# A change to a kernel

A Trainium2 kernel in raw Bass for eight cores. Each change is traced through the code before it is run; then its result is given, and at the end why.

## The inputs

From the reference program:

~~~python
kernel_name = 'mk_cond_resid_d2_seqx_r2_c8b920'
_drawn_inputs = setup_inputs
def setup_inputs(seed: int=0):
    np.random.seed(seed)
    _w = jnp.asarray
    def _rec_inputs():
        import jax
        import jax.numpy as jnp
        _rk = jax.random.key(seed)
        x = 7.22e-05 + 1 * jax.random.normal(jax.random.fold_in(_rk, 1), (8, 512, 1024), jnp.float32)
        _lenS = 512 - jax.random.randint(jax.random.fold_in(_rk, 7), (8,), 0, max(1, 512 // 4) + 1, jnp.int32)
        _lenS2 = 512 - jax.random.randint(jax.random.fold_in(_rk, 8), (8,), 0, max(1, 512 // 4) + 1, jnp.int32)
        cond_2048 = jax.random.bernoulli(jax.random.fold_in(_rk, 11), 0.5063, (8, 1024)).astype(jnp.float32)
        return (x, cond_2048)
    x, cond_2048 = _rec_inputs()
    def _L0_cond_setup():
        import jax, jax.numpy as jnp
        import numpy as np
        NH = 8
        NEG = -1e+30
        key = jax.random.key(seed)
        k1, k2, k3, k4 = jax.random.split(key, 4)
        B, D, T = (4, 512, 1024)
        x = jax.random.normal(k1, (B, D, T), dtype=jnp.float32)
        mask = jax.random.randint(k2, (B, T), 0, 2).astype(jnp.float32)
        lim = float(np.sqrt(6.0 / (D + D)))
        Wq = jax.random.uniform(k3, (D, D), dtype=jnp.float32, minval=-lim, maxval=lim)
        Wo = jax.random.uniform(k4, (D, D), dtype=jnp.float32, minval=-lim, maxval=lim)
        return {'x': x, 'mask': mask, 'Wq': Wq, 'Wo': Wo}
    _L0_cond_all = _L0_cond_setup()
    _L0_cond_in = {k: v for k, v in _L0_cond_all.items() if k in ('Wq', 'Wo')}
    del _L0_cond_all
    def _L1_cond_setup():
        import jax, jax.numpy as jnp
        import numpy as np
        key = jax.random.key(seed)
        k1, k2 = jax.random.split(key)
        B, T, C, K = (4, 2048, 1024, 4)
        x = jax.random.normal(k1, (B, T, C), dtype=jnp.float32)
        w = jax.random.normal(k2, (K, 1, C), dtype=jnp.float32) * 0.1
        return {'x': x, 'w': w}
    _L1_cond_all = _L1_cond_setup()
    _L1_cond_in = {k: v for k, v in _L1_cond_all.items() if k in ()}
    del _L1_cond_all
    return {'x': x, 'cond_2048': cond_2048, 'L0_cond_Wq': _L0_cond_in['Wq'], 'L0_cond_Wo': _L0_cond_in['Wo']}
def setup_inputs(seed=0):
    import zlib
    import numpy as np
    out = dict(_drawn_inputs(seed))
    spreads = {}
    factors = {}
    for name, (base, spread) in spreads.items():
        noise = np.random.default_rng([zlib.crc32(name.encode()), seed]).standard_normal(out[name].shape)
        drawn = base * np.exp(spread * noise) if base else spread * noise
        out[name] = jnp.asarray(drawn.astype(out[name].dtype))
    for name, factor in factors.items():
        out[name] = (out[name] * factor).astype(out[name].dtype)
    return out
~~~

## The kernel

This version passes the check below. Parts that the changes do not touch are left out, as marked.

~~~python
from contextlib import ExitStack
import concourse.bass as bass
from concourse import mybir
F32, F32R, F16, I32 = mybir.dt.float32, mybir.dt.float32r, mybir.dt.float16, mybir.dt.int32
ALU, ACT, AX = mybir.AluOpType, mybir.ActivationFunctionType, mybir.AxisListType
CORES, D, T, HEADS, TAPS = 8, 512, 1024, 8, 8
P = 128
DK = D // HEADS
DC = D // P
PAIRS = HEADS // 2
TT = T // P
SCALE = DK ** -0.5
NEG = -1e30
PAD = TAPS - 1
ROW = PAD + D + TAPS
BANK = 512
SHORT = 576
NT = 5
UNITS = NT * PAIRS
WIDE, HALF = NT * P, SHORT // 2
VALUE_TILES = (0, 1, 2), (3, 4)
X_PAIR, O_BANK, N_BANK, FIFTH = 4, 6, 7, BANK - P
# ... lines 23 to 41 stand in the diff
MEAN_BANK = 6
LAG = 2
DEN_STEP = 2
SHIFT_SPOT = 1, 1
FULL_CONV_STEPS = (2,) * 8
PRODUCT_BUFFERS = 3
FULL_VECTOR_SPOTS = (PAIRS + 1, 0, 1), (PAIRS + 2, 0, 0), (PAIRS + 2, 4, 1)
S0, S1, X0, X1, O, N = SLOTS = range(6)
class Memory:
    pass
class Plan:
    def __init__(self, blocks):
# ... lines 54 to 56 left out
        self.units = [(qb, p) for qb in range(len(blocks)) for p in range(PAIRS)]
        self.n_p, self.n_s = 3, 2
        nt, units = self.nt, range(len(self.units))
        self.use, self.count, self.turn = {}, [0] * len(SLOTS), 0
        for i in range(nt):
            self._add(("T", i), (S0, S1, X0, X1)[i % 4])
        for key in self.opening():
# ... lines 64 to 67 left out
        self.beside = self._beside()
# ... lines 69 to 91 left out
    def _add(self, key, slot=None):
        if key[0] in ("DEN", "RB", "MB"):
# ... lines 94 to 104 left out
    def pieces(self, u):
        heads = [(0, 1)] if u < 2 else [(0,), (1,)]
# ... lines 107 to 111 left out
    def opening(self):
        maxima, following = ([("M", u, piece) for piece in self.pieces(u)] for u in range(2))
# ... lines 114 to 119 left out
    def _beside(self):
        nt, units = self.nt, range(len(self.units))
        beside = {(u, i, late): [] for u in units for i in range(nt) for late in range(2)}
# ... lines 123 to 138 left out
    def maxima_spots(self, u):
        nt, at = self.nt, u - 2
        before = [(at - 1, nt - 1, 1)] if at > 0 else []
        return before + [(at, i, late) for i in range(nt - 2) for late in range(2)]
    def side(self, u, i):
# ... lines 144 to 172 left out
def wait(eng, sem, value):
    if value > 0:
        eng.wait_ge(sem, value)
# ... lines 176 to 204 left out
def take_indices(nc, dve, m, group, found):
    first, end = GROUPS[group]
    dve.wait_ge(m.found, group + 1)
    return nc.vector.tensor_copy(m.token_at[:, first:end], found[:, first:end])
def setup_pool(nc, pool, m):
# ... lines 210 to 215 left out
    nc.gpsimd.memset(m.ident[:], 0.0).then_inc(m.blank, 1)
# ... lines 217 to 220 left out
    nc.gpsimd.memset(m.xg[:, :, 0:PAD], 0.0).then_inc(m.shapes_ready, 1)
# ... lines 222 to 238 left out
        last = nc.tensor.matmul(m.mean_sums[:, c:c + 1], m.mean_row[:, c * P:(c + 1) * P], m.ones[:, 0:1],
                                start=True, stop=True)
# ... lines 241 to 256 left out
        last = nc.tensor.matmul(pos[:, j + 1:TT + 1], m.ones_h[:], m.mask_wide[:, j:j + 1].to_broadcast([P, TT - j]),
                                start=False, stop=True, skip_group_check=True)
# ... lines 259 to 265 left out
def setup_scalar(nc, act, m):
    act.wait_ge(m.shapes_ready, 2)
    nc.scalar.activation(m.ident_r[:], m.ident[:], ACT.Copy).then_inc(m.ident_ready, 1)
    act.wait_ge(m.wq_in, 16)
    nc.scalar.activation(m.wq_hi[:], m.wq_t[:], ACT.Copy).then_inc(m.wq_high, 1)
# ... lines 271 to 319 left out
        last = nc.gpsimd.tensor_tensor(m.wo_lo[:, c, :], m.wo_t[:, c, :], f32(m.wo_hi[:, c, :]), ALU.subtract)
# ... lines 321 to 330 left out
        def sb(name, shape, dt=F32):
            return ctx.enter_context(nc.sbuf_tensor(f"{name}_general", shape, dt))
# ... lines 333 to 338 left out
        r.recip = sb("recip", [P, TT])
# ... lines 340 to 343 left out
def tensor_program(nc, pe, m, r, plan):
# ... lines 345 to 386 left out
    def maxima(u, piece):
        p, (i, a, heads) = plan.units[u][1], piece
        s = claim(("M", u, piece))
        pe.wait_ge(m.q_high, 2 * (p + 1))
        for hh in heads:
            rows = slice(hh * DK, (hh + 1) * DK)
            high = r.q_parts[rows, p, 1, :]
            last = nc.tensor.matmul(s[:, hh, 0:half] if len(heads) > 1 else first_bank(s)[:, 0:half],
                                    high[:, i * P:(i + 1) * P], high[:, a * half:(a + 1) * half], start=True, stop=True)
        filled(last, ("M", u, piece))
# ... lines 397 to 405 left out
    def scores(u, i):
# ... lines 407 to 414 left out
        for n in range(4):
            for hh in range(2):
                rows = slice(hh * DK, (hh + 1) * DK)
# ... lines 418 to 423 left out
    def context(u, i):
        qb, p = plan.units[u]
        nq = plan.blocks[qb][1] - plan.blocks[qb][0]
        if i == 0:
            claim(("O", u))
            pe.wait_ge(m.mean_taken, 1)
            if qb == 0:
                for a in range(2):
                    pe.wait_ge(m.free[plan.slot(("V", p, a))], plan.after(("V", p, a)))
        pe.wait_ge(m.free[plan.slot(("S", u, i))], plan.after(("S", u, i)))
        for hh in range(2):
            last = nc.tensor.matmul(m.psum[O][hh * DK:(hh + 1) * DK, 0:nq],
                                    r.v[:, p, i * P + hh * DK:i * P + (hh + 1) * DK],
                                    r.prob[:, (u * nt + i) % plan.n_p, hh, 0:nq], start=i == 0, stop=i == nt - 1)
        last.then_inc(m.contexts, 1)
# ... lines 439 to 447 left out
    def spread(u):
# ... lines 449 to 459 left out
    def output_rows(j, pairs):
        if pairs[0] == 0:
            claim(("W", j))
        w = bank(("W", j))
        for c in pairs:
            for n, (ct, wo) in enumerate(((r.xt_hi, m.wo_hi), (r.xt_lo, m.wo_hi), (r.xt_hi, m.wo_lo))):
                last = nc.tensor.matmul(w, ct[:, c, j * P:(j + 1) * P], wo[:, c, :],
                                        start=c == 0 and n == 0, stop=c == PAIRS - 1 and n == 2)
        if pairs[-1] == PAIRS - 1:
            filled(last, ("W", j))
# ... lines 470 to 479 left out
    def work(key):
# ... lines 481 to 509 left out
    for key in plan.opening():
        work(key)
    behind = []
# ... lines 513 to 535 left out
def scalar_program(nc, act, m, r, plan):
# ... lines 537 to 555 left out
    def shift(u, hh):
        s = ready(("SH", u, hh))
        row, n = hh * DK, len(plan.tiles(u)) * P
# ... lines 559 to 562 left out
    def probabilities(u, i):
        qb = plan.units[u][0]
        nq = plan.blocks[qb][1] - plan.blocks[qb][0]
        s = ready(("S", u, i))
        step = u * nt + i
        if step >= plan.n_p:
            act.wait_ge(m.contexts, step - plan.n_p + 1)
            act.wait_ge(m.summed, plan.summed(*divmod(step - plan.n_p, nt)))
        drained(nc.scalar.activation(r.prob[:, step % plan.n_p, :, 0:nq], s[:, :, 0:nq], ACT.Exp,
                                     bias=m.tail[:, i:i + 1], scale=SCALE), ("S", u, i))
    def raw_context(u):
# ... lines 574 to 577 left out
        nc.scalar.activation(r.raw[:, u % 2, 0:nq], m.psum[O][:, 0:nq], ACT.Copy).then_inc(m.free[O], 1)
    def high_of_context(u):
# ... lines 580 to 582 left out
        nc.scalar.activation(r.xt_hi[:, p, q0:q1], r.raw[:, u % 2, 0:q1 - q0], ACT.Copy).then_inc(m.ctx_high, 1)
    def mean_values():
        act.wait_ge(m.mean_summed, 1)
        nc.scalar.activation(m.xbar[:], m.mean_sums, ACT.Copy, scale=1.0 / T).then_inc(m.channel_mean, 1)
        act.wait_ge(m.mean_projected, 1)
        nc.scalar.activation(m.mean_hi[:], m.mean_column, ACT.Copy).then_inc(m.mean_high, 1)
    def mean_row():
        s = ready(("MB",))
        drained(nc.scalar.activation(m.mean_row[:], s, ACT.Copy), ("MB",))
    def extra(i):
        if i == 0:
            act.wait_ge(m.wq_low, DC)
            act.wait_ge(m.wo_low, 1)
            act.wait_ge(m.full[N], plan.after(("MB",)))
            act.wait_ge(m.free[N], plan.after(("MB",)))
# ... lines 598 to 601 left out
    def work(key):
        if key[0] == "SH":
            shift(*key[1:])
        elif key[0] == "V":
            copy_values(*key[1:])
        elif key[0] == "Q":
            high_of_projection(*key[1:])
        elif key[0] == "MQ":
            mean_values()
        elif key[0] == "MB":
            mean_row()
# ... lines 613 to 619 left out
    nc.scalar.activation(m.wo_hi[:], m.wo_t[:], ACT.Copy).then_inc(m.wo_high, 1)
    for key in plan.opening():
# ... lines 622 to 635 left out
def vector_program(nc, dve, m, r, plan):
# ... lines 637 to 649 left out
    def low_of_projection(p, a):
# ... lines 651 to 653 left out
        drained(nc.vector.tensor_tensor(low, s[:, 0:half], f32(high), ALU.subtract), ("Q", p, a))
# ... lines 655 to 657 left out
    def maxima(u, piece):
        i, a, heads = piece
        first = plan.tiles(u)[0]
        s = ready(("M", u, piece))
        s = s[:, :, 0:half] if len(heads) > 1 else first_bank(s)[:, 0:half].rearrange("p (o n) -> p o n", o=1)
        drained(nc.vector.tensor_reduce(r.neg_max[:, u % 2, a, heads[0]:heads[-1] + 1, i - first], s, AX.X,
                                        ALU.max, negate=True), ("M", u, piece))
        if piece == plan.pieces(u)[-1]:
            n = len(plan.tiles(u))
            for done in plan.pieces(u)[-2:]:
                dve.wait_ge(m.free[plan.slot(("M", u, done))], plan.after(("M", u, done)))
            if u > 1:
                for hh in range(2):
                    last = ("SH", u - 2, hh)
                    dve.wait_ge(m.full[plan.slot(last)], plan.after(last))
            nc.vector.tensor_tensor(r.neg_row[:, u % 2, 0:2 * n].rearrange("p (h i) -> p h i", h=2),
                                    r.neg_max[:, u % 2, 0, :, 0:n], r.neg_max[:, u % 2, 1, :, 0:n],
                                    ALU.min).then_inc(m.maxima_taken, 1)
    def reciprocals(u):
# ... lines 677 to 680 left out
        drained(nc.vector.reciprocal(r.recip[:, 0:n], s[:, 0:n]), ("DEN", u))
    def normalise(u):
        nq = plan.width(u)
        s = ready(("RB", u))
        dve.wait_ge(m.free[O], plan.after(("O", u)))
# ... lines 686 to 693 left out
    def add_attended(j):
        x, w = m.xg[:, j, PAD:PAD + D], first_bank(ready(("W", j)))
        dve.wait_ge(m.extra_added, j + 1)
        drained(nc.vector.scalar_tensor_tensor(x, w, m.valid[:, j:j + 1], x, ALU.mult, ALU.add), ("W", j))
    def conv_step(j, what):
        n = plan.conv_index[j, what]
        x, y = m.xg[:, j, PAD:PAD + D], m.y[:, j, :]
        wait(dve, m.conv, n)
        if what == "add":
            add_attended(j)
        elif what == 0:
            dve.wait_ge(m.free[plan.slot(("W", j))], plan.after(("W", j)))
# ... lines 706 to 708 left out
        else:
            tap = what - 1
            ins = nc.vector.scalar_tensor_tensor(y, m.xg[:, j, tap:tap + D],
# ... lines 712 to 721 left out
    def work(key):
        if key[0] == "DEN":
            reciprocals(key[1])
        elif key[0] == "RB":
            normalise(key[1])
        elif key[0] == "M":
            maxima(key[1], key[2])
        elif key[0] == "Q":
            low_of_projection(*key[1:])
        elif key[0] == "MQ":
            low_of_mean()
        elif key[0] == "W" and key[3] == PAIRS:
            conv_to(plan.conv_index[key[1], "add"] + 1)
# ... lines 735 to 737 left out
    take_indices(nc, dve, m, len(GROUPS) - 1, m.banks[FOUND_BANKS[-1]]).then_inc(m.indices, 1)
# ... lines 739 to 746 left out
    for key in plan.opening():
# ... lines 748 to 759 left out
def gpsimd_program(nc, pool, m, r, plan):
# ... lines 761 to 772 left out
    pool.wait_ge(m.indices, len(GROUPS))
# ... lines 774 to 776 left out
    pool.wait_ge(m.free[N], plan.after(("MB",)))
# ... lines 778 to 781 left out
    for u, (qb, _) in enumerate(plan.units):
# ... lines 783 to 802 left out
def unit(n):
    return divmod(n, PAIRS)
def joint(n):
    return n >= (NT - 1) * PAIRS
def exps_to(n):
    return 2 * (n + 1) if not joint(n) else 2 * (NT - 1) * PAIRS + n + 1 - (NT - 1) * PAIRS
class Order:
    def __init__(self):
        self.index, self.banks, self.prior = {}, {}, {}
# ... lines 812 to 850 stand in the diff
    def _probabilities(self, n):
        if joint(n):
            return [(("PA", n), (X_PAIR + n % 2,))]
        return [(("PA", n), (X_PAIR,)), (("PV", n), (X_PAIR + 1,))]
# ... lines 855 to 860 stand in the diff
        self.prior[key] = sorted({self.holder[n] for n in regions if n in self.holder})
        self.holder.update({n: key for n in regions})
    def done(self, key):
        return exps_to(key[1]) if key[0] == "S" else self.index[key] + 1
def short_memory(nc, m):
    r = Memory()
    with ExitStack() as ctx:
        def sb(name, shape, dt=F32):
            return ctx.enter_context(nc.sbuf_tensor(f"{name}_short", shape, dt))
        r.xt_hi, r.xt_lo = sb("xt_hi", [P, DC, WIDE], F32R), sb("xt_lo", [P, DC, WIDE], F32R)
# ... lines 871 to 882 stand in the diff
        r.attended_mean = sb("attended_mean", [P, DC])
        r.tap_diag = [sb("tap_diag", [P, TAPS, P], F32R)]
    return r
def late_memory(nc, m, r):
    with ExitStack() as ctx:
        def sb(name, shape, dt=F32):
            return ctx.enter_context(nc.sbuf_tensor(f"{name}_late", shape, dt))
        r.rows_hi = [sb(f"rows_hi{n}", [P, PAD + D], F32R) for n in range(len(TENSOR_TILES))]
        r.rows_lo = [sb(f"rows_lo{n}", [P, PAD + D], F32R) for n in range(len(TENSOR_TILES))]
        r.tap_diag += [sb(f"tap_diag{n}", [P, TAPS, P], F32R) for n in range(1, len(TENSOR_TILES))]
def short_tensor(nc, pe, m, r, order):
    def claim(key):
        for k in order.prior[key]:
            pe.wait_ge(m.taken[k[0]], order.done(k))
        return m.banks[order.banks[key][0]]
    def taken(key):
        pe.wait_ge(m.taken[key[0]], order.done(key))
    def made(ins, key):
        ins.then_inc(m.made[key[0]], 1)
    def turn(out, rows):
        return nc.tensor.matmul(out, rows, m.ident[:], start=True, stop=True, is_transpose=True)
# ... lines 904 to 910 left out
    def project(p, a):
        q = claim(("Q", p, a))
        cols = slice(a * HALF, (a + 1) * HALF)
        if p == 0:
            pe.wait_ge(m.t_high, 3 if a == 0 else NT)
# ... lines 916 to 926 left out
    def values(p, a):
        v = claim(("V", p, a))
        taken(("Q", p, 1))
        pe.wait_ge(m.ident_ready, 1)
        pe.wait_ge(m.blanked, 1)
        for n, i in enumerate(VALUE_TILES[a]):
            for part in (1, 0):
                last = nc.tensor.matmul(v[:, n * P:(n + 1) * P], r.q_parts[:, p, part, i * P:(i + 1) * P],
                                        m.ident_r[:], start=part == 1, stop=part == 0)
# ... lines 936 to 946 stand in the diff
        for term, (own, other) in enumerate(((1, 1), (1, 0), (0, 1))):
            for a in range(2):
                keys = slice(a * HALF, (a + 1) * HALF)
                flags = {"start": term == 0, "stop": term == 2}
                if joint(n):
                    last = nc.tensor.matmul(s[:, a, 0:HALF], r.last_queries[:, p, own, :],
                                            r.q_parts[:, p, other, keys], **flags)
                else:
                    for hh in range(2):
                        rows = slice(hh * DK, (hh + 1) * DK)
                        last = nc.tensor.matmul(m.pairs[hh][:, a, 0:HALF], r.q_parts[rows, p, own, t * P:(t + 1) * P],
                                                r.q_parts[rows, p, other, keys], **flags)
        made(last, ("S", n))
    def turn_probabilities(key):
        kind, n = key
        s = claim(key)
        hh = 1 if kind == "PV" else 0
        pe.wait_ge(m.exps, exps_to(n) if joint(n) or hh else exps_to(n) - 1)
        for i in range(NT - 1):
# ... lines 966 to 984 stand in the diff
        if t == 0:
            taken(("V", p, 1))
        taken(("PA", n))
        if not joint(n):
            taken(("PV", n))
# ... lines 990 to 1012 stand in the diff
        if pairs[-1] == PAIRS - 1:
            made(last, ("W", j))
    def convolve_part(j, part):
        turn = TENSOR_TILES.index(j)
        if part:
            pe.wait_ge(m.rows_low, turn + 1)
            rows = r.rows_lo[turn]
        else:
            claim(("C", j))
            pe.wait_ge(m.taps_spread, (turn + 1) * TAPS)
            pe.wait_ge(m.rows_high, turn + 1)
            rows = r.rows_hi[turn]
        y = m.banks[order.banks["C", j][0]]
        for tap in range(TAPS):
            last = nc.tensor.matmul(y, r.tap_diag[turn][:, tap, :], rows[:, tap:tap + D],
                                    start=part == 0 and tap == 0, stop=part == 1 and tap == TAPS - 1)
        if part:
            made(last, ("C", j))
# ... lines 1031 to 1043 left out
    def work(key):
# ... lines 1045 to 1052 left out
        elif key[0] in ("PA", "PV"):
            turn_probabilities(key)
        elif key[0] == "R":
            spread(key[1])
        elif key[0] == "O":
            context(key[1])
        elif key[0] == "MEAN":
            mean_values()
# ... lines 1061 to 1069 stand in the diff
    for key in order.opening:
        work(key)
# ... lines 1072 to 1084 stand in the diff
    output_rows(NT - 1, [3])
    convolve_part(NT - 1, 0)
    convolve_part(NT - 1, 1)
def short_scalar(nc, act, m, r, order):
    next_product = [0]
    def made(key):
        act.wait_ge(m.made[key[0]], order.done(key))
        return m.banks[order.banks[key][0]]
    def taken(ins, key):
        ins.then_inc(m.taken[key[0]], 1)
    def high_of_rows(i):
        s = made(("T", i))
        nc.scalar.activation(r.xt_hi[:, :, i * P:(i + 1) * P], s.rearrange("p (c n) -> p c n", c=DC),
                             ACT.Copy).then_inc(m.t_high, 1)
    def high_of_projection(p, a):
        s = made(("Q", p, a))
        nc.scalar.activation(r.q_parts[:, p, 1, a * HALF:(a + 1) * HALF], s[:, 0:HALF],
                             ACT.Copy).then_inc(m.q_high, 1)
    def copy_values(p, a):
        s, tiles = made(("V", p, a)), VALUE_TILES[a]
        taken(nc.scalar.activation(r.v[:, p, tiles[0] * P:(tiles[-1] + 1) * P], s[:, 0:len(tiles) * P], ACT.Copy),
              ("V", p, a))
    def probabilities(n):
        for hh in range(1 if joint(n) else 2):
            act.wait_ge(m.maxima_taken, exps_to(n) if joint(n) else exps_to(n) - 1 + hh)
            s = m.pairs[order.pair(n) + hh]
            nc.scalar.activation(r.prob[:, n % 2, hh, :].rearrange("p (a k) -> p a k", a=2), s[:, :, 0:HALF], ACT.Exp,
                                 bias=r.neg_max[:, n % 2, hh:hh + 1], scale=-1.0,
                                 accum_out=r.sums[:, n % 2, hh:hh + 1]).then_inc(m.exps, 1)
# ... lines 1114 to 1123 stand in the diff
        nq = DK if joint(n) else P
        if t > 1 and p == 0:
            act.wait_ge(m.made["W"], order.done(("W", t - 2)))
        act.wait_ge(m.normalised, n + 1)
        nc.scalar.activation(r.ctx_hi[:, t % 2, p, 0:nq], m.banks[O_BANK][:, 0:nq], ACT.Copy).then_inc(m.ctx_high, 1)
    def channel_means(half):
# ... lines 1130 to 1133 left out
    def high_of_wo(c):
        act.wait_ge(m.wo_in, 16)
        nc.scalar.activation(m.wo_hi[:, c, :], m.wo_t[:, c, :], ACT.Copy).then_inc(m.wo_high, 1)
# ... lines 1137 to 1139 left out
    def spread_tap(turn, tap):
        j = TENSOR_TILES[turn]
        act.wait_ge(m.taps_ready, 1)
        factor = m.xg[:, j, PAD + D + tap:PAD + D + tap + 1] if tap < PAD else m.last_tap[:, j:j + 1]
        nc.scalar.activation(r.tap_diag[turn][:, tap, :], m.ident[:], ACT.Copy,
                             scale=factor).then_inc(m.taps_spread, 1)
    def high_of_attended(j):
        act.wait_ge(m.taken["W"], order.done(("W", j)))
        nc.scalar.activation(r.rows_hi[TENSOR_TILES.index(j)][:], m.xg[:, j, 0:PAD + D],
                             ACT.Copy).then_inc(m.rows_high, 1)
    def product(n):
        j, tap = MADE[n]
        if n == 0:
            act.wait_ge(m.taps_ready, 1)
            act.wait_ge(m.taken["MB"], 1)
        if n >= PRODUCTS:
            act.wait_ge(m.extra_added, EXTRAS.index(MADE[n - PRODUCTS]) + 1)
        rows, factor = ((m.mean_row[:], m.invalid[:, j:j + 1]) if tap is None else
                        (m.xg[:, j, tap:tap + D], m.xg[:, j, PAD + D + tap:PAD + D + tap + 1]))
        nc.scalar.activation(r.product[:, n % PRODUCTS, :], rows, ACT.Copy, scale=factor).then_inc(m.extra_made, 1)
    def last_product(j):
        act.wait_ge(m.extra_added, EXTRAS.index((j, None)) + 1)
# ... lines 1162 to 1169 left out
    def copy_convolved(j):
        s = made(("C", j))
        taken(nc.scalar.activation(m.y[:, j, :], s, ACT.Copy), ("C", j))
    def work(key):
        if key[0] == "Q":
            high_of_projection(*key[1:])
        elif key[0] == "V":
            copy_values(*key[1:])
        elif key[0] == "MB":
            mean_row()
        elif key[0] == "PA":
            copy_turned(key)
    for i in range(NT):
        high_of_rows(i)
# ... lines 1184 to 1213 stand in the diff
def short_vector(nc, dve, m, r, order):
    next_step = [0]
    def made(key):
        dve.wait_ge(m.made[key[0]], order.done(key))
        return m.banks[order.banks[key][0]]
    def taken(ins, key):
        ins.then_inc(m.taken[key[0]], 1)
# ... lines 1221 to 1226 left out
    def low_of_projection(p, a):
        s = made(("Q", p, a))
        dve.wait_ge(m.q_high, order.done(("Q", p, a)))
        low, high = (r.q_parts[:, p, n, a * HALF:(a + 1) * HALF] for n in range(2))
        taken(nc.vector.tensor_tensor(low, s[:, 0:HALF], f32(high), ALU.subtract), ("Q", p, a))
    def last_queries(p):
        dve.wait_ge(m.taken["Q"], order.done(("Q", p, 1)))
        dve.wait_ge(m.blanked, 2)
        for hh in range(2):
            rows = slice(hh * DK, (hh + 1) * DK)
            nc.vector.tensor_copy(r.last_queries[rows, p, :, hh * DK:(hh + 1) * DK],
                                  f32(r.q_parts[rows, p, :, (NT - 1) * P:SHORT])).then_inc(m.last_ready, 1)
    def mean_through_wo(chunks):
# ... lines 1240 to 1244 left out
                                                  r.attended_mean[:, c:c + 1])
        if chunks[-1] == DC - 1:
            taken(last, ("MEAN",))
    def maxima(n, hh):
        dve.wait_ge(m.made["S"], n + 1)
        s = m.pairs[order.pair(n) + hh][:, :, 0:HALF]
# ... lines 1251 to 1265 stand in the diff
        dve.wait_ge(m.taken["R"], order.done(("R", n)))
        o = made(("O", n))
        if joint(n):
            for hh in range(2):
                rows, cols = (slice(hh * DK, (hh + 1) * DK),) * 2
                last = nc.vector.tensor_tensor(o[rows, 0:DK], o[rows, 0:DK], r.spread[rows, cols], ALU.mult)
# ... lines 1272 to 1280 left out
    def add_attended(j):
        x, w = m.xg[:, j, PAD:PAD + D], made(("W", j))
        dve.wait_ge(m.extra_added, EXTRAS.index((j, None)) + 1)
        taken(nc.vector.scalar_tensor_tensor(x, w, m.valid[:, j:j + 1], x, ALU.mult, ALU.add), ("W", j))
    def low_of_attended(j):
        turn = TENSOR_TILES.index(j)
        dve.wait_ge(m.taken["W"], order.done(("W", j)))
        dve.wait_ge(m.rows_high, turn + 1)
        nc.vector.tensor_tensor(r.rows_lo[turn][:], m.xg[:, j, 0:PAD + D], f32(r.rows_hi[turn][:]),
                                ALU.subtract).then_inc(m.rows_low, 1)
    def conv_step(j, tap):
        x, y = m.xg[:, j, PAD:PAD + D], m.y[:, j, :]
        if tap == PAD:
            if j < NT:
                dve.wait_ge(m.taken["W"], order.done(("W", j)))
            else:
                dve.wait_ge(m.extra_added, EXTRAS.index((j, None)) + 1)
            dve.wait_ge(m.taken["MB"], 1)
            dve.wait_ge(m.wo_low, DC)
            ins = nc.vector.tensor_scalar(y, x, m.last_tap[:, j:j + 1], None, ALU.mult)
        else:
            dve.wait_ge(m.conv, CONV_STEPS.index((j, tap - 1 if tap else PAD)) + 1)
            ins = nc.vector.scalar_tensor_tensor(y, m.xg[:, j, tap:tap + D],
# ... lines 1304 to 1306 left out
    def conv_to(count):
        for step in CONV_STEPS[next_step[0]:count]:
            conv_step(*step)
        next_step[0] = max(next_step[0], count)
    def work(key):
        if key[0] == "Q":
# ... lines 1313 to 1325 stand in the diff
                            ALU.mult).then_inc(m.chain, 1)
    for i in range(NT):
        low_of_rows(i)
    for key in order.opening:
# ... lines 1330 to 1344 stand in the diff
            last_queries(n - PAIRS)
        if n == TAPS_AT:
            for j in range(TT):
                dve.wait_ge(m.rows_in[j], 16)
            dve.wait_ge(m.shapes_ready, 3)
# ... lines 1350 to 1360 stand in the diff
    normalise(UNITS - 1)
    low_of_context(UNITS - 1)
    add_attended(NT - 1)
    low_of_attended(NT - 1)
    conv_to(len(CONV_STEPS))
def short_gpsimd(nc, pool, m, r, order):
# ... lines 1367 to 1369 left out
    def store(j):
        if j in TENSOR_TILES:
            pool.wait_ge(m.taken["C"], order.done(("C", j)))
        elif j in POOL_TILES:
            pool.wait_ge(m.extra_added, EXTRAS.index((j, PAD - 1)) + 1)
        else:
# ... lines 1376 to 1382 stand in the diff
        j, tap = EXTRAS[n]
        x, y = m.xg[:, j, PAD:PAD + D], m.y[:, j, :]
        if n == 0:
            pool.wait_ge(m.taken["MB"], 1)
        if tap == 0:
            pool.wait_ge(m.last_products, POOL_TILES.index(j) + 1)
        if tap:
            pool.wait_ge(m.extra_added, n)
        if (j, tap) in MADE:
            made = MADE.index((j, tap))
            pool.wait_ge(m.extra_made, made + 1)
            more = r.product[:, made % PRODUCTS, :]
        else:
            more = m.mean_row[:]
        to = x if tap is None else y
        ins = nc.gpsimd.tensor_tensor(to, to, more, ALU.add)
# ... lines 1399 to 1405 stand in the diff
    for j in STORES:
        store(j)
    pool.wait_ge(m.stored, 16 * TT)
def cond_attn_conv(nc, x_rows, x, maskT, wqT, woT, wo, out):
    with ExitStack() as ctx:
        def sb(name, shape, dt=F32):
            return ctx.enter_context(nc.sbuf_tensor(name, shape, dt))
        def sem(name):
            return ctx.enter_context(nc.semaphore(name))
        def sems(name, n):
            return [sem(f"{name}{i}") for i in range(n)]
# ... lines 1417 to 1424 left out
        m.ident, m.ident_r = sb("ident", [P, P]), sb("ident_r", [P, P], F32R)
# ... lines 1426 to 1439 left out
        m.pairs = [s[:] for s in two]
        m.banks = [s[:, a, :] for s in two for a in range(2)] + [s[:, :] for s in one]
        m.psum = m.pairs[0:2] + m.banks[X_PAIR:]
        m.mean_column, m.mean_sums = (m.banks[MEAN_BANK][:, n * DC:(n + 1) * DC] for n in range(2))
        m.iotas, m.blank, m.shapes_ready = sem("iotas"), sem("blank"), sem("shapes_ready")
        m.mask_in, m.mask_ready, m.wq_in = sem("mask_in"), sem("mask_ready"), sem("wq_in")
        m.wo_in, m.counted, m.mirrored = sem("wo_in"), sem("counted"), sem("mirrored")
        m.placed, m.count_ready, m.rows_summed = sem("placed"), sem("count_ready"), sem("rows_summed")
        m.mean_summed = sem("mean_summed")
        m.tokens_ready, m.chosen, m.found = sem("tokens_ready"), sem("chosen"), sem("found")
        m.indices, m.chain, m.ident_ready = sem("indices"), sem("chain"), sem("ident_ready")
        m.wq_high, m.wq_low, m.wo_high = sem("wq_high"), sem("wq_low"), sem("wo_high")
        m.wo_low, m.channel_mean, m.ranges_ready = sem("wo_low"), sem("channel_mean"), sem("ranges_ready")
        m.diag_ready, m.t_high, m.q_high = sem("diag_ready"), sem("t_high"), sem("q_high")
        m.ctx_high, m.ctx_low, m.maxima_taken = sem("ctx_high"), sem("ctx_low"), sem("maxima_taken")
        m.contexts, m.summed, m.conv = sem("contexts"), sem("summed"), sem("conv")
        m.stored, m.zeroed, m.taps_ready = sem("stored"), sem("zeroed"), sem("taps_ready")
        m.mean_projected, m.mean_taken = sem("mean_projected"), sem("mean_taken")
        m.mean_high = sem("mean_high")
        m.extra_made, m.extra_added, m.last_products = sem("extra_made"), sem("extra_added"), sem("last_products")
        m.normalised = sem("normalised")
        m.taps_spread, m.rows_high, m.blanked = sem("taps_spread"), sem("rows_high"), sem("blanked")
# ... lines 1462 to 1468 stand in the diff
        m.rows_in = sems("rows_in", TT)
        m.full, m.free = sems("full", len(SLOTS)), sems("free", len(SLOTS))
        with ExitStack() as early:
            def early_sb(name, shape, dt=F32):
                return early.enter_context(nc.sbuf_tensor(name, shape, dt))
            m.choice = early_sb("choice", [P, TT, T], F16)
            m.order_i, m.order_h = early_sb("order_i", [P, T], I32), early_sb("order_h", [P, T], F16)
            m.before = early_sb("before", [P, P], F16)
# ... lines 1477 to 1489 left out
        def _(pe):
# ... lines 1491 to 1493 left out
        def _(act):
# ... lines 1495 to 1497 left out
        def _(dve):
# ... lines 1499 to 1501 left out
        def _(pool):
# ... lines 1503 to 1505 left out
        def _(sp):
# ... lines 1507 to 1522 left out
~~~

## The check

Each version is built for the chip and then run in the instruction-level simulator with its race detector on. The run must end, and the outputs must be finite and agree with the reference within bounds. A version can fail by a data race, a semaphore race, a deadlock, NaN or inf, wrong values, a read of memory that it has not written, or a refusal by the build. The simulator fills memory that was never written with NaN and refuses most reads of bytes that still belong to an earlier tile. The race detector takes semaphore waits and drains, with what follows from them, as order. Queue order serves between TensorE's matmuls and transposes, except in the row-tile case below; on another engine it does not order a compute instruction's write after an earlier compute instruction's read, whatever the distance. It also counts as data races, when nothing orders them, two engines on one PSUM bank and 32-partition quadrant, reads included; two matmuls from different row tiles of one tiling mode into one bank and quadrant; and two Pool instructions in which different Q7 cores both read or both write the same 16 partitions, the cores being counted from each operand's start partition. A wait on an engine's compute instruction covers its earlier compute instructions. Most reads of SBUF or PSUM bytes last written under another tensor's name are refused, padding included.

## Change 1, to the kernel above

~~~diff
--- before.py
+++ after.py
@@ -23,19 +23,17 @@
 KINDS = "T", "Q", "V", "S", "PA", "PV", "X", "R", "O", "W", "C", "F", "MEAN", "MB"
 BIG = 3e38
 CHAIN = 3
-TENSOR_TILES, POOL_TILES = (0, 2, 4), (7,)
-ATTENDED_AT = {0: 7, 2: 14}
-SPREAD_AT = 5, 10, 14
-MEANS_AT, WO_AT, TAPS_AT = (2, 3), (3, 4), 5
+TENSOR_TILES, POOL_TILES = (4,), (7, 0)
+SPREAD_AT, MEANS_AT, WO_AT, TAPS_AT = 9, (1, 2), (3, 4), 5
 TAP_ORDER = (PAD,) + tuple(range(PAD))
-CONV_STEPS = [(j, tap) for tap in TAP_ORDER for j in (5, 6)] + [(j, tap) for j in (1, 3) for tap in TAP_ORDER]
-CONV_BY = 7 * (0,) + (2, 4, 6, 8, 10, 12, 14, 17, 20, 23, 24, 26, 29)
-EXTRAS = [(0, None), (5, None), (6, None), (1, None), (7, None), (2, None)] + [(7, tap) for tap in range(PAD)] + \
-    [(3, None), (4, None)]
+CONV_STEPS = [(j, tap) for tap in TAP_ORDER for j in (5, 6)] + [(j, tap) for j in (1, 2, 3) for tap in TAP_ORDER]
+CONV_BY = 6 * (0,) + (2, 5, 8, 11, 14, 16, 18, 20, 22, 24, 26, 28, 30, 32)
+EXTRAS = [(j, None) for j in (0, 5, 6, 1, 7)] + [(7, tap) for tap in range(PAD)] + [(2, None), (3, None), (4, None)] + \
+    [(0, tap) for tap in range(PAD)]
 MADE = [(j, tap) for j, tap in EXTRAS if j < NT or tap is not None]
 PRODUCTS = 3
-MADE_BY = 5 * (0,) + (2, 3, 4, 5, 6, 7, 8, 9, 10, 11, 12) + 4 * (12,)
-STORES = 0, 7, 5, 6, 2, 1, 4, 3
+MADE_BY = 5 * (0,) + (2, 4, 5, 6, 8, 9, 11, 12, 14, 15, 17, 18, 19, 19, 19)
+STORES = 7, 5, 6, 0, 1, 2, 3, 4
 GROUPS = (0, 1), (1, 3), (3, 5), (5, TT)
 FOUND_BANKS = 3, 1, 3, 1
 WARM = 2, 2, 3, 2
@@ -812,39 +810,34 @@
         self.counts, self.holder = {}, {}
         self.opening = [(("T", 0), (0,)), (("T", 1), (2,)), (("T", 2), (4,)), (("T", 3), (5,)), (("T", 4), (O_BANK,)),
                         (("Q", 0, 0), (N_BANK,)), (("Q", 0, 1), (4,)), (("Q", 1, 0), (5,))]
-        between = {1: [(("Q", 2, 0), (N_BANK,))], 2: [(("Q", 3, 0), (N_BANK,))], 3: [(("V", 3, 0), (N_BANK,))]}
         beside = {0: [(("Q", 1, 1), (O_BANK,)), (("V", 0, 0), (N_BANK,)), (("V", 0, 1), (4,))],
-                  1: [(("Q", 2, 1), (4,))],
-                  2: [(("Q", 3, 1), (4,))],
-                  3: [(("V", 3, 1), (4,))],
-                  4: [(("MEAN",), (N_BANK,))],
-                  5: [(("MB",), (N_BANK,))],
-                  6: [(("W", 0), (N_BANK,))],
-                  8: [(("C", 0), (N_BANK,))],
-                  10: [(("W", 1), (N_BANK,))],
-                  13: [(("W", 2), (N_BANK,))],
-                  15: [(("C", 2), (N_BANK,))],
-                  17: [(("W", 3), (N_BANK,))]}
-        behind = {1: [(("V", 1, 0), (N_BANK,)), (("V", 1, 1), (5,))],
-                  2: [(("V", 2, 0), (N_BANK,)), (("V", 2, 1), (5,))],
-                  3: [(("F",), (N_BANK,))]}
+                  1: [(("Q", 2, 0), (N_BANK,)), (("Q", 2, 1), (O_BANK,)), (("V", 1, 0), (N_BANK,)),
+                      (("V", 1, 1), (4,))],
+                  2: [(("Q", 3, 0), (N_BANK,)), (("Q", 3, 1), (4,)), (("V", 2, 0), (N_BANK,)), (("V", 2, 1), (5,))],
+                  3: [(("V", 3, 0), (N_BANK,)), (("V", 3, 1), (4,)), (("F",), (5,)), (("MEAN",), (N_BANK,))],
+                  4: [(("MB",), (N_BANK,))],
+                  5: [(("W", 0, 0), (N_BANK,)), (("W", 0, 1), None)],
+                  6: [(("W", 0, 2), None), (("W", 0, 3), None)]}
+        for n in range(PAIRS + 3, UNITS):
+            t, p = divmod(n - 3, PAIRS)
+            beside[n] = [(("W", t, p), (N_BANK,) if p == 0 else None)]
         self.units, self.side = [], []
         for key, regions in self.opening:
             self._add(key, regions)
         for n in range(UNITS):
             row = [(("S", n), (0, 1, 2, 3) if not joint(n) else (2 * (n % 2), 2 * (n % 2) + 1))]
+            if n > 1:
+                row += [(("O", n - 2), (O_BANK,))]
             if n:
-                row += self._probabilities(n - 1)[:1] + between.get(n, []) + self._probabilities(n - 1)[1:]
-                row += [(("R", n - 1), (O_BANK,))] + beside.get(n, []) + [(("O", n - 1), (O_BANK,))]
-            else:
-                row += beside.get(n, [])
-            row += behind.get(n, [])
+                row += self._probabilities(n - 1)
+            row += beside[n]
+            if n:
+                row += [(("R", n - 1), (O_BANK,))]
             for key, regions in row:
                 self._add(key, regions)
             self.units.append([key for key, _ in row])
-            self.side.append([key for key, _ in between.get(n, []) + beside.get(n, []) + behind.get(n, [])])
         n = UNITS - 1
-        for key, regions in [(("W", NT - 1), (N_BANK,))] + self._probabilities(n) + \
+        for key, regions in [(("O", n - 1), (O_BANK,))] + self._probabilities(n) + \
                 [(("R", n), (O_BANK,)), (("O", n), (O_BANK,)), (("C", NT - 1), (0,))]:
             self._add(key, regions)
         self.opening = [key for key, _ in self.opening]
@@ -855,6 +848,9 @@
     def pair(self, n):
         return n % 2 if joint(n) else 0
     def _add(self, key, regions):
+        key = key[:2] if key[0] == "W" else key
+        if regions is None:
+            return
         self.index[key] = self.counts.get(key[0], 0)
         self.counts[key[0]] = self.index[key] + 1
         self.banks[key] = regions
@@ -871,12 +867,12 @@
         r.q_parts = sb("q_parts", [P, PAIRS, 2, WIDE], F32R)
         r.v = sb("v", [P, PAIRS, WIDE])
         r.prob = sb("prob", [P, 2, 2, SHORT])
-        r.turned = sb("turned", [P, 2, WIDE])
+        r.turned, r.fifth = sb("turned", [P, 2, (NT - 1) * P]), sb("fifth", [P, 2, 2, P])
         r.ctx_hi, r.ctx_lo = sb("ctx_hi", [P, 2, PAIRS, P], F32R), sb("ctx_lo", [P, 2, PAIRS, P], F32R)
         r.last_queries = sb("last_queries", [P, PAIRS, 2, P], F32R)
         r.mask_row = sb("mask_row", [P, SHORT])
         r.neg_max, r.sums, r.recip = sb("neg_max", [P, 2, 2]), sb("sums", [P, 2, 2]), sb("recip", [P, 2, 2])
-        r.shares, r.spread = sb("shares", [P, 2, P]), sb("spread", [P, P])
+        r.spread = sb("spread", [P, P])
         r.product = m.x_by_channel[:, 0:2, :].rearrange("p c t -> p (c t)")[:, 0:PRODUCTS * D].rearrange(
             "p (n d) -> p n d", d=D)
         r.xbar = sb("xbar", [P, DC])
@@ -936,11 +932,10 @@
         made(last, ("V", p, a))
     def scores(n):
         t, p = unit(n)
+        if n:
+            turn_fifth(n - 1)
         taken(("Q", p, 1))
         claim(("S", n))
-        if n:
-            wait(pe, m.fifth_taken, n - 2)
-            turn_fifth(n - 1)
         if joint(n):
             pe.wait_ge(m.last_ready, 2 * (p + 1))
         s = m.pairs[order.pair(n)]
@@ -966,19 +961,22 @@
             last = turn(s[:, i * P:(i + 1) * P], r.prob[:, n % 2, hh, i * P:(i + 1) * P])
         made(last, key)
     def turn_fifth(n):
-        pe.wait_ge(m.exps, exps_to(n))
+        wait(pe, m.fifth_taken, n if not joint(n + 1) else n - 1)
         for hh in range(1 if joint(n) else 2):
+            pe.wait_ge(m.exps, exps_to(n) if joint(n) else exps_to(n) - 1 + hh)
             last = turn(m.pairs[order.pair(n + 1)][0:DK, hh, FIFTH:BANK], r.prob[:, n % 2, hh, (NT - 1) * P:SHORT])
         return last
     def spread(n):
         s = claim(("R", n))
+        pe.wait_ge(m.inverted, n + 1)
         if joint(n):
-            pe.wait_ge(m.inverted, n + 1)
-            rows = r.recip[:, n % 2, 0:1].to_broadcast([P, P])
+            last = turn(s[:, P:2 * P], r.recip[:, n % 2, 0:1].to_broadcast([P, P]))
         else:
-            pe.wait_ge(m.widened, n + 1)
-            rows = r.shares[:, n % 2, :]
-        made(turn(s[:, P:2 * P], rows), ("R", n))
+            for hh in range(2):
+                last = nc.tensor.matmul(s[hh * DK:(hh + 1) * DK, P:2 * P],
+                                        r.recip[:, n % 2, hh:hh + 1].to_broadcast([P, DK]), m.ident[:],
+                                        start=True, stop=True)
+        made(last, ("R", n))
     def context(n):
         t, p = unit(n)
         s = claim(("O", n))
@@ -990,23 +988,24 @@
         pe.wait_ge(m.fifth_taken, n + 1)
         for i in range(NT):
             rows = slice(0, P if i < NT - 1 else DK)
+            turned = r.turned[:, :, i * P:(i + 1) * P] if i < NT - 1 else r.fifth[:, n % 2, :, :]
             for hh in range(2):
+                heads = slice(hh * DK, (hh + 1) * DK)
                 if joint(n):
-                    probs = r.turned[rows, 0, i * P + hh * DK:i * P + (hh + 1) * DK]
-                    out = s[hh * DK:(hh + 1) * DK, 0:DK]
+                    probs, out = turned[rows, 0, heads], s[heads, 0:DK]
                 else:
-                    probs, out = r.turned[rows, hh, i * P:(i + 1) * P], s[hh * DK:(hh + 1) * DK, 0:P]
+                    probs, out = turned[rows, hh, :], s[heads, 0:P]
                 last = nc.tensor.matmul(out, r.v[rows, p, i * P + hh * DK:i * P + (hh + 1) * DK], probs,
                                         start=i == 0, stop=i == NT - 1)
         made(last, ("O", n))
     def output_rows(j, pairs):
         if pairs[0] == 0:
             claim(("W", j))
-            pe.wait_ge(m.wo_high, DC)
-            pe.wait_ge(m.wo_low, DC)
         w = m.banks[order.banks["W", j][0]]
         for p in pairs:
             pe.wait_ge(m.ctx_low, j * PAIRS + p + 1)
+            pe.wait_ge(m.wo_high, p + 1)
+            pe.wait_ge(m.wo_low, p + 1)
             for n, (ct, wo) in enumerate(((r.ctx_hi, m.wo_hi), (r.ctx_lo, m.wo_hi), (r.ctx_hi, m.wo_lo))):
                 last = nc.tensor.matmul(w, ct[:, j % 2, p, :], wo[:, p, :],
                                         start=p == 0 and n == 0, stop=p == PAIRS - 1 and n == 2)
@@ -1061,9 +1060,7 @@
         elif key[0] == "MB":
             mean_row()
         elif key[0] == "W":
-            output_rows(key[1], range(PAIRS))
-        elif key[0] == "C":
-            convolve_part(key[1], 0)
+            output_rows(key[1], [key[2]])
         elif key[0] == "F":
             search(nc, pe, m, len(GROUPS) - 1, claim(key))
     idle_products(nc, m, WARM[-1])
@@ -1072,13 +1069,11 @@
     for n in range(UNITS):
         for key in order.units[n]:
             work(key)
-        if ("C", 0) in order.units[n] or ("C", 2) in order.units[n]:
-            convolve_part(order.side[n][0][1], 1)
     last = UNITS - 1
-    output_rows(NT - 1, range(2))
+    turn_fifth(last).then_inc(m.made["X"], 1)
+    context(last - 1)
     turn_probabilities(("PA", last))
-    pe.wait_ge(m.fifth_taken, last - 1)
-    turn_fifth(last).then_inc(m.made["X"], 1)
+    output_rows(NT - 1, [1])
     output_rows(NT - 1, [2])
     spread(last)
     context(last)
@@ -1114,10 +1109,10 @@
             if n and hh == 0:
                 copy_fifth(n - 1)
     def copy_turned(key):
-        taken(nc.scalar.activation(r.turned[:, 0, 0:(NT - 1) * P], made(key), ACT.Copy), key)
+        taken(nc.scalar.activation(r.turned[:, 0, :], made(key), ACT.Copy), key)
     def copy_fifth(n):
         heads = slice(0, 1 if joint(n) else 2)
-        nc.scalar.activation(r.turned[0:DK, heads, (NT - 1) * P:NT * P], m.pairs[order.pair(n + 1)][0:DK, heads, FIFTH:BANK],
+        nc.scalar.activation(r.fifth[0:DK, n % 2, heads, :], m.pairs[order.pair(n + 1)][0:DK, heads, FIFTH:BANK],
                              ACT.Copy).then_inc(m.fifth_taken, 1)
     def high_of_context(n):
         t, p = unit(n)
@@ -1184,30 +1179,23 @@
     for key in order.opening:
         work(key)
     for n in range(UNITS):
+        probabilities(n)
         if n > 1:
             high_of_context(n - 2)
-        probabilities(n)
         for key in order.units[n]:
             work(key)
-        for j, at in ATTENDED_AT.items():
-            if n == at:
-                high_of_attended(j)
-            if n == at + 3:
-                copy_convolved(j)
         if n in MEANS_AT:
             channel_means(MEANS_AT.index(n))
         if n in WO_AT:
             for c in range(2):
-                high_of_wo(DC - 1 - 2 * WO_AT.index(n) - c)
+                high_of_wo(2 * WO_AT.index(n) + c)
         products_to(MADE_BY[n])
-        for turn, at in enumerate(SPREAD_AT):
-            if at <= n < at + 4:
-                for tap in range(2 * (n - at), 2 * (n - at) + 2):
-                    spread_tap(turn, tap)
+        if SPREAD_AT <= n < SPREAD_AT + TAPS:
+            spread_tap(0, n - SPREAD_AT)
     high_of_context(UNITS - 2)
-    copy_turned(("PA", UNITS - 1))
     act.wait_ge(m.made["X"], 1)
     copy_fifth(UNITS - 1)
+    copy_turned(("PA", UNITS - 1))
     high_of_context(UNITS - 1)
     high_of_attended(NT - 1)
     copy_convolved(NT - 1)
@@ -1251,15 +1239,11 @@
         nc.vector.tensor_tensor_reduce(s, s, r.mask_row[:].rearrange("p (a k) -> p a k", a=2), -SCALE, BIG, ALU.add,
                                        ALU.min, r.neg_max[:, n % 2, hh:hh + 1]).then_inc(m.maxima_taken, 1)
     def copy_turned(n):
-        taken(nc.vector.tensor_copy(r.turned[:, 1, 0:(NT - 1) * P], made(("PV", n))), ("PV", n))
+        taken(nc.vector.tensor_copy(r.turned[:, 1, :], made(("PV", n))), ("PV", n))
     def invert(n):
         heads = slice(0, 1 if joint(n) else 2)
         dve.wait_ge(m.exps, exps_to(n))
         nc.vector.reciprocal(r.recip[:, n % 2, heads], r.sums[:, n % 2, heads]).then_inc(m.inverted, 1)
-        if not joint(n):
-            dve.wait_ge(m.inverted, n + 1)
-            nc.vector.tensor_copy(r.shares[:, n % 2, :].rearrange("p (h k) -> p h k", h=2),
-                                  r.recip[:, n % 2, :].unsqueeze(2).to_broadcast([P, 2, DK])).then_inc(m.widened, 1)
     def copy_spread(n):
         taken(nc.vector.tensor_copy(r.spread[:], made(("R", n))[:, P:2 * P]), ("R", n))
     def normalise(n):
@@ -1313,13 +1297,11 @@
             low_of_projection(*key[1:])
         elif key[0] == "PV":
             copy_turned(key[1])
-        elif key[0] == "R":
-            copy_spread(key[1])
         elif key[0] == "F":
-            taken(take_indices(nc, dve, m, len(GROUPS) - 1, m.banks[N_BANK]), key)
+            taken(take_indices(nc, dve, m, len(GROUPS) - 1, m.banks[order.banks[key][0]]), key)
         elif key[0] == "MEAN":
             mean_through_wo(range(DC))
-        elif key[0] == "W":
+        elif key[0] == "W" and key[2] == PAIRS - 1:
             add_attended(key[1])
     low_of_wq(nc, dve, m)
     nc.vector.tensor_scalar(r.mask_row[:], m.order_h[:, 0:SHORT], m.rank[:, TT:TT + 1], NEG, ALU.is_ge,
@@ -1330,15 +1312,16 @@
         work(key)
     dve.wait_ge(m.chain, CHAIN + 1)
     for n in range(UNITS):
+        maxima(n, 0)
+        if not joint(n):
+            maxima(n, 1)
         if n > 1:
             normalise(n - 2)
-        maxima(n, 0)
+        for key in order.units[n]:
+            if key[0] != "R":
+                work(key)
         if n > 1:
             low_of_context(n - 2)
-        if not joint(n):
-            maxima(n, 1)
-        for key in order.units[n]:
-            work(key)
         if n == 1:
             choose(nc, dve, m, len(GROUPS) - 1)
         if PAIRS <= n < 2 * PAIRS:
@@ -1350,11 +1333,10 @@
             nc.vector.tensor_scalar(m.last_tap[:], m.xg[:, :, ROW - 1], 1.0, None,
                                     ALU.add).then_inc(m.taps_ready, 1)
             dve.wait_ge(m.taps_ready, 1)
-        for j, at in ATTENDED_AT.items():
-            if n == at:
-                low_of_attended(j)
         conv_to(CONV_BY[n])
         invert(n)
+        if n:
+            copy_spread(n - 1)
     normalise(UNITS - 2)
     low_of_context(UNITS - 2)
     copy_spread(UNITS - 1)
@@ -1376,7 +1358,7 @@
             pool.wait_ge(m.conv, CONV_STEPS.index((j, PAD - 1)) + 1)
         scatter(j)
     def low_of_wo_chunk(c):
-        pool.wait_ge(m.wo_high, DC - c)
+        pool.wait_ge(m.wo_high, c + 1)
         nc.gpsimd.tensor_tensor(m.wo_lo[:, c, :], m.wo_t[:, c, :], f32(m.wo_hi[:, c, :]),
                                 ALU.subtract).then_inc(m.wo_low, 1)
     def extra(n):
@@ -1399,7 +1381,7 @@
         ins.then_inc(m.extra_added, 1)
     pool.wait_ge(m.taken["F"], 1)
     gather(nc, pool, m, len(GROUPS) - 1)
-    for c in reversed(range(DC)):
+    for c in range(DC):
         low_of_wo_chunk(c)
     for n in range(len(EXTRAS)):
         extra(n)
@@ -1462,7 +1444,7 @@
         m.made = {kind: sem(f"made_{kind}") for kind in KINDS}
         m.taken = {kind: sem(f"taken_{kind}") for kind in KINDS if kind not in ("S", "O")}
         m.exps, m.inverted, m.last_ready = sem("exps"), sem("inverted"), sem("last_ready")
-        m.widened, m.fifth_taken = sem("widened"), sem("fifth_taken")
+        m.fifth_taken = sem("fifth_taken")
         m.taken["S"], m.taken["O"] = m.exps, m.ctx_low
         m.rows_low, m.wo_rows_in = sem("rows_low"), sem("wo_rows_in")
         m.x_in = sems("x_in", 2)
~~~

### Trace

1. Hunks, in order.
- Constants: `TENSOR_TILES` becomes (4,), `POOL_TILES` (7, 0); CONV_STEPS, EXTRAS, MADE_BY and STORES follow; ATTENDED_AT goes.
- Order: `between` and `behind` vanish. Row n is S(n), O(n-2), PA/PV(n-1), beside, R(n-1). W is split by pair. F uses bank 5, Q(2,1) bank 6.
- `_add`: W keys are cut to two parts; None regions are skipped.
- Memory: `turned` shrinks, `fifth` [P,2,2,P] is new, `shares` goes.
- Tensor: turn_fifth moves before the claim with new waits; spread uses matmuls; context reads `fifth`; the tail changes.
- Scalar: exps precede high_of_context; the wo order and spread_tap change.
- Vector: `widened` goes; copy_spread moves to the end of the unit; add_attended runs on pair 3.
- Pool: wo chunks ascend. Semaphore `widened` is removed.

2. Row building. `beside` has 0..6, and the loop adds 7..19: n=7 gives W(1,0), n=10 gives W(1,3), n=19 gives W(4,0). The tail does pairs 1, 2, 3 of tile 4. Tile 0 has pairs 0,1 in unit 5 and 2,3 in unit 6. `key = key[:2] if key[0] == "W" else key` registers each W once, in bank 7, and `made` fires only when `pairs[-1] == PAIRS - 1`. Counts agree.

3. Does turn_fifth overwrite a fifth block not yet copied? Non-joint n: `wait(pe, m.fifth_taken, n ...)` covers copy_fifth(n-1). For n=15, joint(16) is true, so the wait is 14, yet both fifth(14) and fifth(15) use pairs[0], columns 384 to 511. exps >= 31 covers only head 0's Exp, and copy_fifth(14) follows that Exp on ScalarE. This count alone is too low.

4. Other order for that place: PE runs R(14) in unit 15, before scores(16). Its claim waits on its prior holder O(13), hence ctx_low >= 14, set by VectorE's low_of_context(13). That body is left out. It is unchanged, and its ordering after ctx_high is the one the ctx_hi subtraction needs. ScalarE issues high_of_context(13) in unit 15 after `probabilities(n)`, thus after copy_fifth(14). A wait on an engine's compute instruction covers its earlier compute instructions, so the gap in step 3 is closed by `row += [(("R", n - 1), (O_BANK,))]`, subject to that left-out wait.

5. Joint trips: turn_fifth(16) writes bank 2, with 15 and exps 33. turn_fifth(17) writes bank 0, and 16 covers copy_fifth(15). turn_fifth(18) waits 17 for copy_fifth(16) in bank 2. turn_fifth(19) waits 18, writes bank 0 after S18's Exp, and its copy waits on made X. The later C(4) in bank 0 waits rows_high, issued after copy_fifth(19).

6. Bank collisions while head 1 is still live. turn_fifth head 0 writes bank 0 after head 0's Exp; head 1 is in banks 2,3. Head 1's fifth block goes into bank 1 only at exps_to(n). copy_fifth reads banks 0,1 while VectorE may run maxima(n,1) in banks 2,3. These are different banks, as the Trainium skill's PSUM page demands.

7. `fifth` slots: copy_fifth(n) follows Exp(n+1), which needs S(n+1); context(n-2) preceded that on PE in unit n. The copy writes rows 0:DK, and context's last tile reads 0:DK, so no unwritten rows are read. `turned` has one slot: copy_turned(n) waits made PA/PV(n), and row n+1 places O(n-1) before them. Safe.

8. spread: stationary recip broadcast [128,64], moving ident [128,128], output [64,128] on column tiles 0 and 64. Each row becomes the reciprocals by query, the value the old transpose of shares gave. The M=64 outputs clear bits in different quadrants. `m.inverted` replaces `widened`. Reuse of recip by invert(n+2) follows copy_spread(n), which waited for R(n).

9. r.spread write after read: normalise(n-2) reads it in unit n, then copy_spread(n-1) writes it. VectorE queue order is not enough, but copy_spread waits made R(n-1), whose claim waits ctx_low from low_of_context(n-2), later than normalise. Ordered. normalise(n-2) finds copy_spread(n-2) from the end of unit n-1.

10. Can unit n cycle? PE O(n-2) needs PA/PV copies, fifth_taken n-1 and copy_spread(n-2), all from unit n-1. VectorE normalises, then ScalarE's high copy, then low_of_context, which frees R(n-1). VectorE's row work before low_of_context needs PV, Q, F, MEAN and W, all issued by PE before R. copy_spread(n-1) comes last. W in unit n needs ctx_low n-2, from unit n-1. No cycle.

11. Early banks. Unit 1: Q(2,1) in bank 6 has prior Q(1,1); R0 then waits for taken Q(2,1). V(1,1) in bank 4 waits PA0. Unit 3: F in bank 5 has prior PV2; PV3 waits taken F. `m.banks[order.banks[key][0]]` reads that bank. MEAN follows V(3,0) in bank 7; MB and W0 follow.

12. Extras: MADE has 19 entries. (2,None) is index 9, made by unit 11, and add_attended(2) is in unit 14. (3,None) index 10 is also unit 11. The (0,tap) products begin at index 12, in unit 13. They read xg tile 0 after add_attended(0), VectorE unit 6: ScalarE's wait on maxima_taken of unit 13 covers it. last_product's end and products_to are left out; last_products >= 2 for tile 0 matches `POOL_TILES.index(j) + 1`.

13. Convolution: 40 steps. Tile 1 starts at step 16 in unit 12, after add_attended in unit 10; tile 2 at 24 in unit 16, after unit 14; tile 3 in the tail, after unit 18. Product slots wait on extra_added three back. Store of tile 0 waits for (0,6), the last extra. Tile 4's eight taps are spread in units 9..16.

14. wo: ScalarE makes chunks 0..3 in units 3,4; Pool waits c+1; PE waits p+1. Conv still waits wo_low DC. MEANS moves to units 1,2 for MEAN in unit 3; channel_means' own waits are left out.

15. Space: turned -1024 B, fifth +2048 B, shares -1024 B; net zero per partition, and late rows shrink. Tail: O18 needs fifth_taken 19 and PA18, both unit 19; PA19's copy waits PE after O18; R19 follows ctx_low 19.

16. Weighing: no fault stands. The riskiest access is turn_fifth(15) over fifth(14), whose own count is too low but which R14's claim orders. Residual doubt sits in left-out bodies: channel_means, last_product, low_of_context. The forecast is a pass.

Verdict before the run: it passes the check (chance of passing: 75 in 100).

### Result

The version passed the check. It also gave the right result on a Trainium2 chip.

## Why change 1 passed

A near version failed with a data race:

~~~text
RaceCondition: Single-core race (core 0)
WRITE(turned_short) without proper synchronization with prior op READ(turned_short) which is PE instruction #220, but this WRITE is only synchronized with PE instructions through #211.
Prior Instruction I-362 :  PE Matmult out=[dt.float32@bank6_set:[[512, 64], [1, 128]]] in=[dt.float32@turned_short_set+512:[[1280, 64], [1, 128]], dt.float32@v_short_set+512:[[2560, 64], [1, 64]]] start_tensor_calc=False stop_tensor_calc=True tile_size=(64, 64) tile_position=(0, 0) 
[cut]
~~~

From that version to this one (the hunks that bear on the fault; one other is left out):

~~~diff
--- before.py
+++ after.py
@@ -868,5 +868,5 @@
         r.v = sb("v", [P, PAIRS, WIDE])
         r.prob = sb("prob", [P, 2, 2, SHORT])
-        r.turned = sb("turned", [P, 2, WIDE])
+        r.turned, r.fifth = sb("turned", [P, 2, (NT - 1) * P]), sb("fifth", [P, 2, 2, P])
         r.ctx_hi, r.ctx_lo = sb("ctx_hi", [P, 2, PAIRS, P], F32R), sb("ctx_lo", [P, 2, PAIRS, P], F32R)
         r.last_queries = sb("last_queries", [P, PAIRS, 2, P], F32R)
@@ -989,10 +989,11 @@
         for i in range(NT):
             rows = slice(0, P if i < NT - 1 else DK)
+            turned = r.turned[:, :, i * P:(i + 1) * P] if i < NT - 1 else r.fifth[:, n % 2, :, :]
             for hh in range(2):
+                heads = slice(hh * DK, (hh + 1) * DK)
                 if joint(n):
-                    probs = r.turned[rows, 0, i * P + hh * DK:i * P + (hh + 1) * DK]
-                    out = s[hh * DK:(hh + 1) * DK, 0:DK]
+                    probs, out = turned[rows, 0, heads], s[heads, 0:DK]
                 else:
-                    probs, out = r.turned[rows, hh, i * P:(i + 1) * P], s[hh * DK:(hh + 1) * DK, 0:P]
+                    probs, out = turned[rows, hh, :], s[heads, 0:P]
                 last = nc.tensor.matmul(out, r.v[rows, p, i * P + hh * DK:i * P + (hh + 1) * DK], probs,
                                         start=i == 0, stop=i == NT - 1)
@@ -1109,8 +1110,8 @@
                 copy_fifth(n - 1)
     def copy_turned(key):
-        taken(nc.scalar.activation(r.turned[:, 0, 0:(NT - 1) * P], made(key), ACT.Copy), key)
+        taken(nc.scalar.activation(r.turned[:, 0, :], made(key), ACT.Copy), key)
     def copy_fifth(n):
         heads = slice(0, 1 if joint(n) else 2)
-        nc.scalar.activation(r.turned[0:DK, heads, (NT - 1) * P:NT * P], m.pairs[order.pair(n + 1)][0:DK, heads, FIFTH:BANK],
+        nc.scalar.activation(r.fifth[0:DK, n % 2, heads, :], m.pairs[order.pair(n + 1)][0:DK, heads, FIFTH:BANK],
                              ACT.Copy).then_inc(m.fifth_taken, 1)
     def high_of_context(n):
~~~

The tightest place is the fifth block. In each row O(n-2) now stands after S(n), while ScalarE runs `copy_fifth(n - 1)` right after unit n's first Exp, which needs only S(n). With one buffer, the copy of fifth(n-1) may overwrite fifth(n-2) while `context(n-2)` still reads it.

The line that holds is `r.fifth[0:DK, n % 2, heads, :]`. The slot's previous reader is then context(n-3), which PE issues in unit n-1, before S(n). The Exp's chain through S(n) therefore covers it.

The near version kept the block in `r.turned[..., (NT - 1) * P:NT * P]`. Its message names a read of `turned_short_set+512` over 64 rows, with `start_tensor_calc=False stop_tensor_calc=True`, into bank 6. That is head 0's last tile in `context`. The write is covered only through #211, and the read is #220. Its `v_short` offset of 512 is pair 0, tile 4, head 0. The ten matmuls of context(0) follow the last one of S(2) on PE, so if that one is #211, the ninth of the ten is #220, as the message has it. The printed part of the message is cut before the write, but in the printed code only `copy_fifth` writes that block, and the one that waits through S(2) alone is copy_fifth(1).

The deciding rule is the check's: the write needs a wait or drain chain to the earlier read. In the passing kernel before the change, O(n-1) stood in row n, ahead of S(n+1), so one buffer was enough.

The trace in hindsight. Step 7 decided it: two slots, with context(n-2) issued in unit n before S(n+1).

Step 10 has one false count: "W in unit n needs ctx_low n-2" fails for unit 5, where pairs 0 and 1 of tile 0 need 1 and 2, not 3. In unit 6 pair 2 needs 3 and pair 3 needs 4, which is n-2; from unit 7 on the count is exact, and the conclusion stands.

Step 16 ranked turn_fifth(15) as riskiest, whereas the near run points at the `fifth` slots. Steps 3 and 4 recount correctly, but step 4 rests on the left-out body of `low_of_context`; steps 12 and 14 rest on left-out `last_product` and `channel_means`. The pass settles those doubts for the simulator, and the chip run gave the right result.

To carry over. When a consumer is moved one unit later on its queue, recount how many units each buffer it reads must live, and check that the writer's wait chain reaches the last read of the slot it overwrites.
